# A change to a kernel

A Trainium2 kernel in raw Bass for eight cores. Each change is traced through the code before it is run; then its result is given, and at the end why.

## The inputs

The reference program's inputs, by name, type and shape, before any split over the cores:

~~~text
x: float32 [8, 128, 256]
ctx_2048: float32 [8, 128, 256]
mask_1xSxS2_ff0: float32 [1, 128, 128]
L0_xattn_Wq: float32 [256, 2048]
L0_xattn_bq: float32 [2048]
L0_xattn_Wk: float32 [256, 512]
L0_xattn_bk: float32 [512]
L0_xattn_Wv: float32 [256, 512]
L0_xattn_bv: float32 [512]
L0_xattn_Wo: float32 [2048, 256]
L0_xattn_qn_w: float32 [128]
L0_xattn_kn_w: float32 [128]
L0_ffn_gate_weight: float32 [32, 256]
L0_ffn_gate_up_proj: float32 [32, 192, 256]
L0_ffn_down_proj: float32 [32, 256, 96]
L1_xattn_wq: float32 [256, 256]
L1_xattn_bq: float32 [256]
L1_xattn_wkv: float32 [512, 256]
L1_xattn_bkv: float32 [512]
L1_xattn_wp: float32 [256, 256]
L1_xattn_bp: float32 [256]
L1_ffn_gate_w: float32 [1024, 256]
L1_ffn_gate_b: float32 [1024]
L1_ffn_val_w: float32 [1024, 256]
L1_ffn_val_b: float32 [1024]
L1_ffn_out_w: float32 [256, 1024]
L1_ffn_out_b: float32 [256]
~~~

## The kernel

This version passes the check below. Parts that the changes do not touch are left out, as marked.

~~~python
from contextlib import ExitStack
import concourse.bass as bass
from concourse import mybir
P = 128
BANK = 512
F32 = mybir.dt.float32
F32R = mybir.dt.float32r
BF16 = mybir.dt.bfloat16
ALU = mybir.AluOpType
ACT = mybir.ActivationFunctionType
AX_X = mybir.AxisListType.X
CORES = 8
B, S, D = 8, 128, 256
KC = D // P
NH0, NKV0, HD0 = 16, 4, 128
GH = NH0 // NKV0
NE, TOPK, INTER = 32, 8, 96
THRESHOLD = 0.8
EG = 4
NG = NE // EG
GW = EG * INTER
GT = GW // P
# ... lines 23 to 28 left out
HIDDEN = 4 * D
HALF = HIDDEN // 2
QUARTER = HIDDEN // 4
QUADRANT = 32
HP = QUADRANT // HD1
HT = HIDDEN // P
RND = 12582912.0
LN_EPS, RMS_EPS = 1e-5, 1e-6
WGU = 2 * KC * GW
WDN = GT * D
WM = WGU + WDN
LEAD = 3
AHEAD = 3
# ... lines 42 to 67 stand in the diff
""".split()
def build(nc, io, out):
    with ExitStack() as ctx:
        room = ctx
        def sb(name, shape, dt=F32):
            return room.enter_context(nc.sbuf_tensor(name, shape, dt))
        psum = ctx.enter_context(nc.psum_tensor("psum", [P, 8 * BANK], F32))
        bank = [psum[:, i * BANK:(i + 1) * BANK] for i in range(8)]
        s = {n: ctx.enter_context(nc.semaphore(n)) for n in SIGNALS}
        wq_in = [ctx.enter_context(nc.semaphore(f"wq_in{g}")) for g in range(NKV0)]
        wo_in = [ctx.enter_context(nc.semaphore(f"wo_in{g}")) for g in range(NKV0)]
        wm_in = [ctx.enter_context(nc.semaphore(f"wm_in{g}")) for g in range(NG)]
# ... lines 80 to 87 left out
        wm = sb("wm", [P, NG, WM])
        wf = sb("wf", [P, 3, KC * HIDDEN])
        bias1 = sb("bias1", [P, ROWS])
        ident = sb("ident", [P, P])
        ones = sb("ones", [P, P])
        pos_half = sb("pos_half", [P, 1])
        neg_half = sb("neg_half", [P, 4])
# ... lines 95 to 98 left out
        wsum = sb("wsum", [P, 3])
# ... lines 100 to 103 left out
        mv = sb("mv", [P, 4, 2])
        vpe = sb("vpe", [P, 4])
        rstd = sb("rstd", [P, 4])
        xn = sb("xn", [P, D])
        xn_t = sb("xn_t", [P, 2, KC, S])
        x1 = sb("x1", [P, D])
# ... lines 110 to 113 left out
        wkv0 = sb("wkv0", [P, 2, KC, NKV0 * HD0])
        wq_mask = sb("wq_mask", [P, NKV0 * KC * GH * HD0 + S])
        wq = wq_mask[:, 0:NKV0 * KC * GH * HD0].rearrange("p (g c n) -> p g c n", g=NKV0, c=KC)
        mask = wq_mask[:, NKV0 * KC * GH * HD0:]
        wo = sb("wo", [P, NH0, D])
# ... lines 119 to 129 left out
        sc = sb("sc", [P, 2, GH * S])
        nmax = sb("nmax", [P, NH0])
        prob = sb("prob", [P, 2, GH * S])
        rsum = sb("rsum", [P, NH0])
        rinv = sb("rinv", [P, NH0])
        probn = sb("probn", [P, 2, GH * S])
        p_t = sb("p_t", [P, 2, GH * S])
# ... lines 137 to 142 stand in the diff
        cum_inv = sb("cum_inv", [P, 1])
        active = sb("active", [P, TOPK])
        kept = sb("kept", [P, TOPK])
        kept_sum = sb("kept_sum", [P, 1])
# ... lines 147 to 159 stand in the diff
        whole = sb("whole", [P, D])
        centred = sb("centred", [P, D + 1])
        by_127 = sb("by_127", [P, D])
# ... lines 163 to 171 stand in the diff
        x4_t = sb("x4_t", [P, KC, S], BF16)
        unit = sb("unit", [P, 3])
        inv_unit = sb("inv_unit", [P, 1])
# ... lines 175 to 201 left out
        prob1 = sb("prob1", [P, NH1, S])
        p1_t = sb("p1_t", [P, 4, HB * S])
        pv1_t = sb("pv1_t", [P, 4, S])
# ... lines 205 to 216 stand in the diff
        hid_rnd = sb("hid_rnd", [P, HIDDEN])
        hid_t = sb("hid_t", [P, HT, S], BF16)
        y = sb("y", [P, D])
        SA, SB, TURN, QA, QB, PT, OT, ACC = 0, 7, 2, 4, 5, 6, 3, 1
# ... lines 221 to 226 left out
        s1_bank = (bank[4], bank[5], bank[6], bank[7])
        H_BANK = (0, 4, 5, 3)
        turned_quarter = lambda i: by_head(bank[H_BANK[i]][:, 0:QUARTER], QUARTER // P)
# ... lines 230 to 236 stand in the diff
            if g in SPLIT_DOWN:
                engine.wait_ge(s["h_split"], SPLIT_DOWN.index(g) + 1)
            else:
# ... lines 240 to 242 left out
        def down_place(g):
            if g < PAIRED:
                return wdh[:, :], wdl[:, :]
            i, half = divmod(g - PAIRED, 2)
            at = slice(half * WDN, (half + 1) * WDN)
# ... lines 248 to 250 left out
        heads = lambda g: slice(g * GH, (g + 1) * GH)
        @block.sync
        def _(sp):
            sp.dma_start(first[:, :], io["first"]).then_inc(s["first_in"], 16)
            sp.dma_start(wkv0[:, 0], io["wk0"]).then_inc(s["wk_in"], 16)
            for g in range(NKV0 - 1):
                sp.dma_start(wq[:, g], io["wq"][g]).then_inc(wq_in[g], 16)
            sp.dma_start(wq_mask[:, (NKV0 - 1) * KC * GH * HD0:], io["wq_mask"]).then_inc(wq_in[NKV0 - 1], 16)
            sp.dma_start(wf[:, 0, :], io["gate_w"]).then_inc(s["wf_in0"], 16)
            sp.dma_start(wkv0[:, 1], io["wv0"]).then_inc(s["wv_in"], 16)
            sp.dma_start(wf[:, 1, :], io["val_w"]).then_inc(s["wf_in1"], 16)
# ... lines 262 to 268 stand in the diff
            sp.dma_start(bias1[:, :], io["bias1"].partition_broadcast(P)).then_inc(s["bias1_in"], 16)
            sp.wait_ge(s["done"], 1)
            sp.dma_start(out, y[:, :]).then_inc(s["out_stored"], 16)
            sp.wait_ge(s["out_stored"], 16)
        @block.tensor
        def _(pe):
            def turn(to, src, n, signal):
                for c in range(n):
                    last = nc.tensor.transpose(to[:, c * P:(c + 1) * P], src[:, c * P:(c + 1) * P], ident[:, :])
# ... lines 278 to 283 left out
            pe.wait_ge(s["ident"], 2)
            pe.wait_ge(s["xn1"], 1)
            turn(bank[TURN], xn, KC, "x1_turned")
            pe.wait_ge(s["bk_in"], 16)
            nc.tensor.matmul(bank[SA], ones[:, :], bk_row[:, :], start=True, stop=False)
            keep_clock(WARM_KEYS, bank[QA])
            pe.wait_ge(s["first_in"], 16)
            pe.wait_ge(s["wk_in"], 16)
# ... lines 292 to 294 left out
            def queries(g):
                if g == 0:
                    pe.wait_ge(s["x1_kept"], 1)
# ... lines 298 to 389 left out
            def weight_sizes(to, first, end):
                pe.wait_ge(s["wsum"], end)
                nc.tensor.matmul(to[:, first:end], ones[:, :], wsum[:, first:end], start=True, stop=True).then_inc(s["gamma_made"], 1)
            out_projection(1, 0, GH)
            pe.wait_ge(s["scores_read"], NKV0)
# ... lines 395 to 400 left out
            pe.wait_ge(s["p_kept"], NKV0)
            for j in range(2):
                for r in range(KC):
                    for c in range(KC):
                        last = nc.tensor.transpose(bank[(SA, PT)[j]][:, c * D + r * P:c * D + (r + 1) * P],
                                                   wqp[:, j * KC + r, c * P:(c + 1) * P], ident[:, :])
                last.then_inc(s["wqp_turned"], 1)
            pe.wait_ge(s["xn2"], 1)
# ... lines 409 to 415 stand in the diff
                last = nc.tensor.matmul(bank[TURN][:, D:D + NE], xn_t[:, 1, c, :], gate_t[:, c, :], start=c == 0, stop=c == KC - 1)
            last.then_inc(s["logits"], 1)
            def gate_up(g):
                pe.wait_ge(wm_in[g], 16)
                if g == 0:
                    pe.wait_ge(s["o_kept"], NKV0)
# ... lines 422 to 425 left out
                if g == 2:
                    pe.wait_ge(s["gamma_ready"], 1)
                if g >= 3:
                    pe.wait_ge(s["weighed"], g - 2)
                if g >= LEAD:
                    pe.wait_ge(s["x_lo"], 1)
                    for half in range(2):
                        pe.wait_ge(s["wgu_lo"], 2 * (g - LEAD) + half + 1)
                        for c in range(KC):
                            at = slice((half * KC + c) * GW, (half * KC + c + 1) * GW)
# ... lines 436 to 442 left out
                for half in range(2):
                    for c in range(KC):
                        at = (half * KC + c) * GW
# ... lines 446 to 448 left out
            def turn_hidden(g):
# ... lines 450 to 459 left out
                turn(turned_bank(g), h0[:, g % 3], GT, "h_turned")
            def down(g):
                wait_kept(pe, g)
                to = bank[ACC][:, 0:D]
                if g not in SPLIT_DOWN:
# ... lines 465 to 471 stand in the diff
                    for t in range(GT):
                        high, low = (w[:, t * D:(t + 1) * D] for w in place)
                        h_high, h_low = (h[:, g % 2, t * P:(t + 1) * P] for h in (hh, hl))
                        nc.tensor.matmul(to, h_high, high, start=False, stop=False)
                        nc.tensor.matmul(to, h_high, low, start=False, stop=False)
                        last = nc.tensor.matmul(to, h_low, high, start=False, stop=g == NG - 1 and t == GT - 1)
                last.then_inc(s["down"], 1)
            for g in range(AHEAD):
                gate_up(g)
            for g in range(NG - AHEAD):
# ... lines 482 to 484 left out
                    turn_hidden(PAIRED + 1)
                down(g)
            for g in range(NG - AHEAD, NG):
# ... lines 488 to 494 stand in the diff
                for j in range(4):
                    nc.tensor.matmul(place(j, c), q1_bias[quadrant(j), c, :], kd[quadrant(j), c, :, :], start=True, stop=False)
# ... lines 497 to 506 stand in the diff
            for j in range(KC):
                if q1_bank[j] is bank[0]:
                    pe.wait_ge(s["gamma_ready"], 2)
# ... lines 510 to 512 left out
                last.then_inc(s["q1_made"], 1)
            def scores1(c):
# ... lines 515 to 517 left out
                last.then_inc(s["s1"], 1)
            def turn_probs1(j):
                for r in range(HB):
                    if j < 3 and r == 0:
                        pe.wait_ge(s["s1_exp"], j + 1)
                    if j == 3 and r % HP == 0:
                        pe.wait_ge(s["s1_exp"], j + 1 + r // HP)
                    last = nc.tensor.transpose(p1_bank[j][:, r * S:(r + 1) * S], prob1[:, j * HB + r, :], ident[:, :])
                last.then_inc(s["p1_turned"], 1)
            def attend1(j):
                if j < 3:
                    pe.wait_ge(s["p1_kept0"], j + 1)
                else:
                    pe.wait_ge(s["p1_kept1"], 1)
# ... lines 532 to 560 left out
            pe.wait_ge(s["o_ready"], 1)
            turn(bank[TURN], whole, KC, "o_turned")
            pe.wait_ge(s["o1_kept"], 1)
            pe.wait_ge(s["wp_split"], 2)
# ... lines 565 to 568 left out
            last.then_inc(s["out1"], 1)
# ... lines 570 to 573 left out
            nc.tensor.transpose(bank[UNITS][0:3 * QUADRANT, 0:P], units[:, :], ident[:, :]).then_inc(s["x4_turned"], 1)
            pe.wait_ge(s["x4_kept"], 1)
            pe.wait_ge(s["wf_ready"], 1)
            for half in range(2):
                at = slice(half * HALF, (half + 1) * HALF)
                for c in range(KC):
                    nc.tensor.matmul(s1_bank[half], x4_t[:, c, :], w_ffn[:, 0, c * HIDDEN:][:, at], start=c == 0, stop=False)
                if half == 0:
# ... lines 582 to 588 stand in the diff
                    pe.wait_ge(s["val_b_split"], 3)
                nc.tensor.matmul(s1_bank[2 + half], units_t[:, :], val_b[:, at], start=False, stop=True).then_inc(s["mm_val"], 1)
            keep_clock(WARM_HIDDEN, bank[TURN])
            for quarter, signal, n in ((0, "h_ready0", 1), (3, "h_ready1", 1), (1, "h_ready0", 2), (2, "h_ready0", 2)):
                pe.wait_ge(s[signal], n)
# ... lines 594 to 600 stand in the diff
                                            start=i == 0 and r == 0, stop=i == 3 and r == HT // 4 - 1)
            last.then_inc(s["ffn_out"], 1)
        @block.vector
        def _(dve):
            steps = [0]
            def chained(ins):
                steps[0] += 1
                ins.then_inc(s["chain"], 1)
                dve.wait_ge(s["chain"], steps[0])
            def moments(n, src):
                i = n - 1
                chained(nc.vector.bn_stats(stats[:, i, :], src))
                chained(nc.vector.bn_aggr(mv[:, i, :], stats[:, i, :]))
            def variance(n):
                i = n - 1
                nc.vector.tensor_scalar(vpe[:, i:i + 1], mv[:, i, 1:2], LN_EPS, None, ALU.add).then_inc(s[f"vpe{n}"], 1)
            def normed(n, src):
# ... lines 618 to 636 stand in the diff
            moments(1, x[:, :])
            variance(1)
            normed(1, x).then_inc(s["xn1"], 1)
            nc.vector.scalar_tensor_tensor(key_scale[:, :], cols[:, QN], float(HD0) ** 0.5, cols[:, KN], ALU.mult, ALU.mult
                                           ).then_inc(s["key_scale"], 1)
            dve.wait_ge(s["head_mask"], 3)
            nc.vector.tensor_reduce(pair_mask[:, :], head_mask[:, :].rearrange("p (i j) -> p j i", j=HP), AX_X, ALU.add
                                    ).then_inc(s["pair_mask"], 1)
            def key_sums():
                dve.wait_ge(s["keys0"], K_SQ)
                chained(nc.vector.tensor_reduce(k_sum[:, 0, :], by_head(k_sq[:, :], NKV0), AX_X, ALU.add))
                nc.vector.tensor_scalar(k_sum[:, 1, :], k_sum[:, 0, :], HD0 * RMS_EPS, None, ALU.add).then_inc(s["keys0"], 1)
            def scale_keys():
                dve.wait_ge(s["keys0"], K_NORM)
                nc.vector.tensor_tensor(by_head(k_scaled[:, :], NKV0), by_head(bank[SA], NKV0), spread(k_norm[:, :], HD0),
                                        ALU.mult).then_inc(s["keys0"], 1)
            def keep_queries(g):
                dve.wait_ge(s["q_made"], g + 1)
                nc.vector.tensor_tensor(by_head(q_t[:, g, :], GH), by_head(q_bank[g % 2], GH),
                                        spread(cols[:, g * GH:(g + 1) * GH], S), ALU.add).then_inc(s["q_kept"], 1)
            def query_sums(g):
                dve.wait_ge(s["ssq"], g + 1)
                nc.vector.tensor_scalar(q_eps[:, heads(g)], bank[TURN][:, D + g * GH:D + (g + 1) * GH], HD0 * RMS_EPS, None,
                                        ALU.add).then_inc(s["q_eps"], 1)
            def masked_scores(g):
                dve.wait_ge(s["scores"], g + 1)
                dve.wait_ge(s["q_norm"], g + 1)
                if g == 0:
                    dve.wait_ge(wq_in[NKV0 - 1], 16)
# ... lines 666 to 679 left out
            def scales_of_wqp():
                dve.wait_ge(s["wqp_in"], 16)
                for j in range(2):
                    last = nc.vector.tensor_reduce(w_amax[:, j * KC:(j + 1) * KC], wqp[:, j * KC:(j + 1) * KC, :], AX_X, ALU.max,
                                                   apply_absolute_value=True)
# ... lines 685 to 728 left out
            def gammas(n, at):
                dve.wait_ge(s["gamma_made"], n)
                chained(nc.vector.tensor_scalar(gamma[:, at], sums_of_wf[n - 1][:, at], 1.0 / (D * HIDDEN), 1e-5, ALU.mult, ALU.max))
                nc.vector.reciprocal(ginv[:, at], gamma[:, at]).then_inc(s["gamma_ready"], 1)
            def clipped_wf(j):
                dve.wait_ge(s["wf_raw"], j + 1)
                nc.vector.tensor_scalar(wf[:, j, :], wf[:, j, :], RND + 1.0, RND - 1.0, ALU.min, ALU.max).then_inc(s["wf_clipped"], 1)
            def ternary_wf(j):
# ... lines 737 to 743 stand in the diff
            chained(nc.vector.bn_stats(stats[:, 1, :], x1[:, :]))
            chained(nc.vector.bn_aggr(mv[:, 1, :], stats[:, 1, :]))
            nc.vector.tensor_scalar(xn[:, :], x1[:, :], mv[:, 1, 0:1], None, ALU.subtract).then_inc(s["xn2"], 1)
            nc.vector.tensor_scalar(vpe[:, 1:2], mv[:, 1, 1:2], LN_EPS, None, ALU.add).then_inc(s["vpe2"], 1)
# ... lines 748 to 756 stand in the diff
            dve.wait_ge(s["rstd2"], 1)
            chained(nc.vector.tensor_reduce(r_max[:, :], bank[TURN][:, D:D + NE], AX_X, ALU.max, negate=True))
            nc.vector.tensor_tensor(r_max[:, :], r_max[:, :], rstd[:, 1:2], ALU.mult).then_inc(s["r_max"], 1)
# ... lines 760 to 762 left out
            chained(nc.vector.tensor_tensor_scan(cum[:, 1:], top[:, :], top[:, :], 0.0, ALU.add, ALU.bypass))
            chained(nc.vector.reciprocal(cum_inv[:, :], cum[:, TOPK:]))
            chained(nc.vector.tensor_scalar(active[:, :], cum[:, 0:TOPK], cum_inv[:, 0:1], THRESHOLD, ALU.mult, ALU.is_lt))
# ... lines 766 to 776 left out
            def weighed_gate_times_up(g):
# ... lines 778 to 780 left out
                for e in range(EG):
                    at = slice(e * INTER, (e + 1) * INTER)
# ... lines 783 to 785 left out
            def low_gate_up(g, half):
                dve.wait_ge(s["wgu_hi"], 2 * (g - LEAD) + half + 1)
                at = slice(half * WGU // 2, (half + 1) * WGU // 2)
                nc.vector.tensor_tensor(wgl[:, g % 2, at], wm[:, g, at], wgh[:, g % 2, at].bitcast(F32), ALU.subtract
                                        ).then_inc(s["wgu_lo"], 1)
            def low_down(g):
                dve.wait_ge(s["wdn_hi"], SPLIT_DOWN.index(g) + 1)
                high, low = down_place(g)
                nc.vector.tensor_tensor(low, wm[:, g, WGU:], high.bitcast(F32), ALU.subtract).then_inc(s["wdn_lo"], 1)
# ... lines 795 to 821 left out
            weighed_gate_times_up(6)
            low_down(5)
            low_hidden(5)
# ... lines 825 to 835 stand in the diff
            for c in range(KC):
# ... lines 837 to 842 stand in the diff
                first = (0 if c else 4) + 2 * pair
                if n == 0:
                    for j in range(2):
                        two = psum[:, (first + j) * BANK:(first + j) * BANK + HP * S].rearrange("p (u k) -> p u k", u=HP)
                        nc.vector.tensor_reduce(nmax1[:, j * HP:(j + 1) * HP], two, AX_X, ALU.max, negate=True).then_inc(s["s1_max"], 1)
                    return
                four = psum[:, first * BANK:(first + 2) * BANK].rearrange("p (j u k) -> p j u k", j=2, u=4)[:, :, 0:HP]
                nc.vector.tensor_reduce(nmax1[:, n * HB:(n + 1) * HB].rearrange("p (j i) -> p j i", j=2), four, AX_X, ALU.max,
                                        negate=True).then_inc(s["s1_max"], 1)
            def keep_probs1(j):
                dve.wait_ge(s["p1_turned"], j + 1)
                nc.vector.tensor_copy(p1_t[:, j, :], p1_bank[j]).then_inc(s["p1_kept0"], 1)
            def keep_values1(j):
                dve.wait_ge(s["pv1"], j + 1)
                nc.vector.tensor_copy(pv1_t[:, j, :], p1_bank[j][:, 0:S]).then_inc(s["pv1_kept0"], 1)
            def weighted_values(pair):
                dve.wait_ge(s["pv1_turned"], pair + 1)
# ... lines 860 to 862 left out
                nc.vector.tensor_tensor(by_head(o1[:, pair * P:(pair + 1) * P], HALF1), part[:, :, 0:HD1], spread(rinv1[:, h], HD1),
                                        ALU.mult).then_inc(s["o1_made"], 1)
# ... lines 865 to 884 left out
            nc.vector.tensor_scalar(whole[:, :], o1_127[:, :], inv[:, 1:2], RND, ALU.mult, ALU.add).then_inc(s["o_ready"], 1)
# ... lines 886 to 906 left out
            floor = nc.vector.tensor_scalar(hid[:, HIDDEN + 1:], inv_unit[:, :], ratio[:, 0:1], 1e-5, ALU.mult, ALU.mult)
            ternary_wf(2)
            chained(floor)
            def hidden(half):
                dve.wait_ge(s["gate_silu"], half + 1)
                dve.wait_ge(s["mm_val"], half + 1)
                at = slice(half * HALF, (half + 1) * HALF)
# ... lines 914 to 936 left out
        def _(act):
# ... lines 938 to 953 left out
            def exps(g):
# ... lines 955 to 957 left out
                for r in range(GH):
                    h = g * GH + r
                    last = nc.scalar.activation(prob[:, g % 2, r * S:(r + 1) * S], sc[:, g % 2, r * S:(r + 1) * S], ACT.Exp,
                                                bias=nmax[:, h:h + 1], accum_out=rsum[:, h:h + 1])
                last.then_inc(s["exps"], 1)
            def keep_probs(g):
# ... lines 964 to 966 left out
                nc.scalar.activation(p_t[:, g % 2], bank[PT], ACT.Copy).then_inc(s["p_kept"], 1)
            def keep_out(g):
# ... lines 969 to 971 left out
                nc.scalar.activation(o_t[:, g % 2], bank[OT], ACT.Identity, bias=cols[:, BV0][:, g:g + 1]).then_inc(s["o_kept"], 1)
            keep_x(1)
            act.wait_ge(s["keys0"], K_MADE)
            nc.scalar.activation(k_sq[:, :], bank[SA], ACT.Square).then_inc(s["keys0"], 1)
# ... lines 976 to 979 left out
            def sizes(j):
                act.wait_ge(s[f"wf_in{j}"], 16)
                act.wait_ge(s["q_made"], 2 if j == 0 else NKV0)
                if j == 2:
# ... lines 984 to 990 stand in the diff
            exps(0)
            squares(3)
# ... lines 993 to 998 stand in the diff
            keep_probs(1)
            exps(3)
            keep_probs(2)
# ... lines 1002 to 1004 left out
            for c in range(KC):
                last = nc.scalar.activation(k1_t[:, c, :], bank[QA][:, c * S:(c + 1) * S], ACT.Identity, bias=cols[:, BK1][:, c:c + 1])
            last.then_inc(s["k1_kept"], 1)
# ... lines 1008 to 1013 stand in the diff
            keep_x(2)
            act.wait_ge(s["x2_kept"], 1)
            nc.scalar.activation(xh[:, :, :], xn_t[:, 1], ACT.Copy).then_inc(s["x_hi"], 1)
            for j in range(2):
                act.wait_ge(s["wqp_turned"], j + 1)
                nc.scalar.activation((wq_whole, wp_t)[j][:, :, :], by_head(bank[(SA, PT)[j]], KC), ACT.Copy).then_inc(s["wqp_kept"], 1)
            act.wait_ge(s["r_max"], 1)
            nc.scalar.activation(r_ex[:, 0:NE], bank[TURN][:, D:D + NE], ACT.Exp, bias=r_max[:, 0:1], scale=rstd[:, 1:2]).then_inc(s["ex"], 1)
            nc.scalar.activation(seen[:, 1:2], ident[:, 0:1], ACT.Silu)
            def silus(g):
# ... lines 1024 to 1026 left out
                nc.scalar.activation(silu[:, g % 2, :], gu_bank[g % 3][0][:, 0:GW], ACT.Silu, scale=rstd[:, 1:2]).then_inc(s["silu"], 1)
            def keep_hidden(g):
                act.wait_ge(s["h_turned"], g + 1)
                if g >= 2:
                    act.wait_ge(s["down"], g - 1)
                if g not in SPLIT_DOWN:
                    nc.scalar.activation(h0_t[:, g % 2, :], turned_bank(g)[:, 0:GW], ACT.Copy).then_inc(s["h_kept"], 1)
                else:
                    nc.scalar.activation(hh[:, g % 2, :], turned_bank(g)[:, 0:GW], ACT.Copy).then_inc(s["h_hi"], 1)
            def high_gate_up(g, half):
# ... lines 1037 to 1039 left out
                at = slice(half * WGU // 2, (half + 1) * WGU // 2)
                nc.scalar.activation(wgh[:, g % 2, at], wm[:, g, at], ACT.Copy).then_inc(s["wgu_hi"], 1)
            def high_down(g):
# ... lines 1043 to 1047 left out
                nc.scalar.activation(down_place(g)[0], wm[:, g, WGU:], ACT.Copy).then_inc(s["wdn_hi"], 1)
# ... lines 1049 to 1074 left out
            high_down(5)
            silus(7)
            keep_hidden(5)
# ... lines 1078 to 1086 stand in the diff
            nc.scalar.activation(x3_t[:, :, :], by_head(bank[TURN][:, 0:D], KC), ACT.Copy, bias=-RND).then_inc(s["x3_kept"], 1)
            raw_wf(2)
            def exps1(n):
                c, pair = divmod(n, 2)
                for r in range(HB):
                    if r % HP == 0:
                        act.wait_ge(s["s1_max"], r // HP + 1 if n == 0 else n + 2)
                    h = n * HB + r
                    src = score_bank[c][2 * pair + r // HP][:, r % HP * S:(r % HP + 1) * S]
                    last = nc.scalar.activation(prob1[:, h, :], src, ACT.Exp, bias=nmax1[:, h:h + 1])
                    if r == HB - 1 or n == 3 and r == HP - 1:
# ... lines 1098 to 1127 stand in the diff
                nc.scalar.activation(gate_s[:, half * HALF:(half + 1) * HALF], s1_bank[half], ACT.Silu, scale=unit[:, 0:1]
                                     ).then_inc(s["gate_silu"], 1)
            for half in range(2):
                at = slice(half * HALF, (half + 1) * HALF)
                act.wait_ge(s["hid_dve"], half + 1)
                nc.scalar.activation(hid_127[:, at], hid[:, at], ACT.Copy, scale=127.0).then_inc(s["hid_by_127"], 1)
# ... lines 1134 to 1137 left out
            for i, quarter in ((0, 0), (2, 1)):
                act.wait_ge(s["hid_turned"], i + 1)
                nc.scalar.activation(turned_place(quarter), turned_quarter(quarter), ACT.Copy, bias=-RND).then_inc(s["hid_kept1"], 1)
        @block.gpsimd
        def _(pool):
            nc.gpsimd.memset(ident[:, :], 0.0).then_inc(s["ident"], 1)
            nc.gpsimd.memset(pos_half[:, :], 0.5).then_inc(s["powers"], 1)
            nc.gpsimd.memset(neg_half[:, :], -0.5).then_inc(s["powers"], 1)
            pool.wait_ge(s["ident"], 1)
            nc.gpsimd.affine_select(out=ident[:, :], in_=ident[:, :], compare_op=ALU.not_equal, fill=1.0,
                                    base=0, pattern=[[-1, P]], channel_multiplier=1).then_inc(s["ident"], 1)
            def inverse_std(n):
                i = n - 1
                pool.wait_ge(s[f"vpe{n}"], 1)
                nc.gpsimd.tensor_tensor(rstd[:, i:i + 1], vpe[:, i:i + 1], neg_half[:, 0:1], ALU.pow).then_inc(s[f"rstd{n}"], 1)
# ... lines 1153 to 1164 left out
            def normed_probs(g):
# ... lines 1166 to 1168 left out
                nc.gpsimd.tensor_tensor(by_head(probn[:, g % 2], GH), by_head(prob[:, g % 2], GH), spread(rinv[:, heads(g)], S),
                                        ALU.mult).then_inc(s["probs"], 1)
            pool.wait_ge(s["keys0"], K_SUMS)
            nc.gpsimd.tensor_tensor(k_norm[:, :], k_sum[:, 1, :], neg_half[:, :], ALU.pow).then_inc(s["keys0"], 1)
# ... lines 1173 to 1180 left out
            def spread_keys(c):
                keys = k1_t[:, c, :].rearrange("p (o e) -> p o e", o=1).broadcast_to([P, HP, S])
                nc.gpsimd.tensor_tensor(kd[:, c], keys, spread(pair_mask[:, :], S), ALU.mult).then_inc(s["keys1"], 1)
            pool.wait_ge(s["first_in"], 16)
# ... lines 1185 to 1189 left out
            inverse_std(2)
            pool.wait_ge(s["gate_up"], 1)
            nc.gpsimd.memset(v1b[:, :], 1.0).then_inc(s["v1_ready"], 1)
            pool.wait_ge(s["weighed"], NG)
            nc.gpsimd.memset(units[:, :], 0.0).then_inc(s["units_zeroed"], 1)
            pool.wait_ge(s["bias1_in"], 16)
            pool.wait_ge(s["v1_kept"], 1)
# ... lines 1197 to 1219 stand in the diff
            nc.gpsimd.tensor_tensor(std4[:, :], squares4[:, 1:2], pos_half[:, :], ALU.pow).then_inc(s["std4"], 1)
            pool.wait_ge(s["x4_ready"], 2)
            nc.gpsimd.tensor_tensor(x3b[:, :], x3[:, :], bias1[:, BO], ALU.add).then_inc(s["x3_biased"], 1)
def lay_out(i):
    import numpy as np
    a = {n: np.asarray(w) for n, w in i.items()}
    def chunked(w):
        return w.reshape(-1, P, w.shape[1]).transpose(1, 0, 2)
    wq = chunked(a["L0_xattn_Wq"]).reshape(P, KC, NKV0, GH * HD0).transpose(2, 0, 1, 3)
    cols = np.concatenate([
        a["L0_xattn_bq"].reshape(NH0, HD0).T, a["L0_xattn_bv"].reshape(NKV0, HD0).T,
        a["L0_xattn_qn_w"][:, None], a["L0_xattn_kn_w"][:, None],
        a["L1_xattn_bq"].reshape(KC, P).T, a["L1_xattn_bkv"][:D].reshape(KC, P).T], axis=1)
    gu = a["L0_ffn_gate_up_proj"]
# ... lines 1234 to 1247 stand in the diff
    return [{**shared, "in_first": np.ascontiguousarray(first[b])} for b in range(CORES)]
def kernel(**inputs):
    import numpy as np
    import concourse.bacc as bacc
# ... lines 1252 to 1254 left out
    io = {n[3:]: nc.dram_tensor(n, w.shape, mybir.dt.from_np(w.dtype), kind="ExternalInput").ap() for n, w in maps[0].items()}
# ... lines 1256 to 1259 left out
~~~

## The check

Each version is built for the chip and then run in the instruction-level simulator with its race detector on. The run must end, and the outputs must be finite and agree with the reference within bounds. A version can fail by a data race, a semaphore race, a deadlock, NaN or inf, wrong values, a read of memory that it has not written, or a refusal by the build. The simulator fills memory that was never written with NaN and refuses most reads of bytes that still belong to an earlier tile.

## Change 1, to the kernel above

~~~diff
--- before.py
+++ after.py
@@ -42,26 +42,26 @@
 PAIRED = 4
 SPLIT_DOWN = (1, 3, 4, 5)
 WHOLE_DOWN = tuple(g for g in range(NG) if g not in SPLIT_DOWN)
-WARM_START, WARM_KEYS, WARM_QUERY, WARM_MAXIMA, WARM_NORM, WARM_PROBS, WARM_OUT, WARM_HIDDEN = 11, 1, 8, 1, 9, 2, 5, 10
+WARM_START, WARM_KEYS, WARM_QUERY, WARM_MAXIMA, WARM_NORM, WARM_PROBS, WARM_OUT, WARM_HIDDEN = 11, 1, 4, 1, 8, 2, 5, 10
 BQ0, BV0, QN, KN, BQ1, BK1 = (slice(a, a + n) for a, n in ((0, NH0), (16, NKV0), (20, 1), (21, 1), (22, KC), (24, KC)))
 COLS = 26
-BV1, BP, BG, BVAL, BO = (slice(a, a + n) for a, n in (
-    (0, D), (D, D), (2 * D, HIDDEN), (2 * D + HIDDEN, HIDDEN), (2 * D + 2 * HIDDEN, D)))
-ROWS = 3 * D + 2 * HIDDEN
+BV1, BP, BO = (slice(a, a + D) for a in (0, D, 2 * D))
+ROWS = 3 * D
+BG, BVAL = slice(0, HIDDEN), slice(HIDDEN, 2 * HIDDEN)
 K_MADE, K_SQ, K_SUMS, K_NORM, K_SCALED, K_TURNED, K_KEPT = range(1, 8)
 SIGNALS = """
-first_in bk_in wk_in wv_in wkv1_in wqp_in bias1_in wf_in0 wf_in1 wf_in2 out_stored
+first_in bk_in wk_in wv_in wkv1_in wqp_in bias1_in rows_in wf_in0 wf_in1 wf_in2 out_stored
 ident ones bk_zeroed head_mask powers key_scale
-vpe1 rstd1 xn1 x1_turned x1_kept vpe2 rstd2 xn2 x2_turned x2_kept vpe3 rstd3 std4
+vpe1 rstd1 xn1 x1_turned x1_kept vpe2 rstd2 xn2 x2_turned x2_kept rstd3 std4
 keys0 v_made v_kept
 q_made q_kept q_sq ssq q_eps q_norm scores scores_read maxima exps sums_inverted probs p_turned p_kept pv o_kept y0 x1_added
 logits r_max ex x_hi x_lo wgu_hi wgu_lo wdn_hi wdn_lo
 gate_up silu weighed h_turned h_hi h_split h_kept down
 k1_made k1_kept v1_made v1_kept v1_ready pair_mask keys1
 wqp_scale wqp_ready wqp_turned wqp_kept wp_split units_zeroed
-wsum gamma_made gamma_ready wf_raw wf_clipped wf_ready
-x3_scale x3_ready x3_turned x3_kept q1_made q1_kept0 q1_kept1 s1 s1_max s1_exp p1_turned p1_kept0 p1_kept1
-pv1 pv1_kept0 pv1_kept1 pv1_turned o1_made o1_by_127 o_ready o_turned o1_kept out1 x2_biased x3_added
+wsum gamma_made gamma_ready wf_raw wf_clipped wf_ready wf1_ready
+x2_summed x3_centred x3_by_127 x3_var x3_scale x3_ready x3_turned x3_kept q1_made q1_kept0 q1_kept1 s1 s1_max s1_exp p1_turned p1_kept0 p1_kept1
+pv1 pv1_kept0 pv1_kept1 pv1_turned o1_made o1_by_127 o_ready o_turned o1_kept out1 x3_added
 unit x4_centred x4_by_127 x4_var x4_ready x4_turned x4_kept mm_gate mm_val gate_b_split val_b_split gate_silu
 h_inv h_ready0 h_ready1 hid_dve hid_by_127 hid_turned hid_kept0 hid_kept1 ffn_out x3_biased done
 chain
@@ -137,6 +137,14 @@
         o_t = sb("o_t", [P, 2, GH * S])
         layer0.close()
         room = ctx
+        w_ffn = sb("w_ffn", [P, 3, KC * HIDDEN], BF16)
+        gate_b = sb("gate_b", [3 * QUADRANT, HIDDEN], F32R)
+        val_b = sb("val_b", [3 * QUADRANT, HIDDEN], F32R)
+        kd = sb("kd", [P, KC, HP, S])
+        q1_bias = sb("q1_bias", [P, KC, S])
+        gamma = sb("gamma", [P, 3])
+        ginv = sb("ginv", [P, 3])
+        ratio = sb("ratio", [P, 3])
         r_max = sb("r_max", [P, 1])
         top = sb("top", [P, TOPK])
         cum = sb("cum", [P, TOPK + 1])
@@ -147,13 +155,8 @@
         kept_inv = sb("kept_inv", [P, 2])
         find = sb("find", [P, TOPK])
         comb = sb("comb", [P, NE])
-        kd = sb("kd", [P, KC, HP, S])
         wq_whole = sb("wq_whole", [P, KC, D], BF16)
         wp_t = sb("wp_t", [P, KC, D])
-        q1_bias = sb("q1_bias", [P, KC, S])
-        gamma = sb("gamma", [P, 3])
-        ginv = sb("ginv", [P, 3])
-        w_ffn = sb("w_ffn", [P, 3, KC * HIDDEN], BF16)
         amax = sb("amax", [P, 4])
         scale = sb("scale", [P, 4])
         inv = sb("inv", [P, 4])
@@ -163,9 +166,11 @@
         squares4 = sb("squares4", [P, 2])
         x3_sum = sb("x3_sum", [P, 1])
         std4 = sb("std4", [P, 1])
-        ratio = sb("ratio", [P, 3])
         nmax1 = sb("nmax1", [P, NH1])
         rinv1 = sb("rinv1", [P, NH1])
+        x2 = sb("x2", [P, D])
+        x2_sum = sb("x2_sum", [P, 1])
+        squares3 = sb("squares3", [P, 2])
         x2b = sb("x2b", [P, D])
         x3 = sb("x3", [P, D])
         x3b = sb("x3b", [P, D])
@@ -205,12 +210,10 @@
         wp_hi = sb("wp_hi", [P, KC, D], F32R)
         wp_lo = sb("wp_lo", [P, KC, D], F32R)
         o1_127 = sb("o1_127", [P, D])
-        val_b = sb("val_b", [3 * QUADRANT, HIDDEN], F32R)
         attention1.close()
         room = ctx
         units = sb("units", [P, 3 * QUADRANT])
         units_t = sb("units_t", [3 * QUADRANT, P], F32R)
-        gate_b = sb("gate_b", [3 * QUADRANT, HIDDEN], F32R)
         gate_s = sb("gate_s", [P, HIDDEN])
         hid = sb("hid", [P, HIDDEN + 2])
         hid_127 = sb("hid_127", [P, HIDDEN])
@@ -230,7 +233,7 @@
         turned_place = lambda i: hid_t[:, i * HT // 4:(i + 1) * HT // 4, :]
         UNITS = 6
         sums_of_wf = (bank[SB], bank[0][:, 2 * S:])
-        val_row = wm[QUADRANT:QUADRANT + 1, 1, HIDDEN:2 * HIDDEN]
+        ffn_rows = wkv0[:, :, :, :].rearrange("p j c n -> p (j c n)")
         third = lambda a: a[QUADRANT:QUADRANT + 1]
         block = ctx.enter_context(nc.Block())
         def wait_kept(engine, g):
@@ -262,7 +265,7 @@
             sp.dma_start(wkv1_gate[:, :], io["wkv1"]).then_inc(s["wkv1_in"], 16)
             sp.dma_start(wqp[:, :, :], io["wqp"]).then_inc(s["wqp_in"], 16)
             for g in range(NKV0):
-                sp.dma_start(wo[:, heads(g), :], io["wo"][:, heads(g), :]).then_inc(wo_in[g], 16)
+                sp.dma_start(wo[:, heads(g), :], io["wo"][g]).then_inc(wo_in[g], 16)
             for g in range(NG):
                 sp.dma_start(wm[:, g, :], io["wm"][g]).then_inc(wm_in[g], 16)
             sp.dma_start(wf[:, 2, :], io["out_w"]).then_inc(s["wf_in2"], 16)
@@ -409,7 +412,6 @@
             pe.wait_ge(s["q_eps"], NKV0)
             turn(bank[TURN], xn, KC, "x2_turned")
             pe.wait_ge(s["x1_added"], 1)
-            nc.tensor.matmul(bank[ACC][:, 0:D], ident[:, :], x1[:, :], start=True, stop=False)
             pe.wait_ge(s["x2_kept"], 1)
             pe.wait_ge(s["wkv1_in"], 16)
             for c in range(KC):
@@ -465,7 +467,7 @@
                     for t in range(GT):
                         at = WGU + t * D
                         last = nc.tensor.matmul(to, h0_t[:, g % 2, t * P:(t + 1) * P], wm[:, g, at:at + D],
-                                                start=False, stop=g == NG - 1 and t == GT - 1)
+                                                start=g == 0 and t == 0, stop=g == NG - 1 and t == GT - 1)
                 else:
                     pe.wait_ge(s["wdn_lo"], SPLIT_DOWN.index(g) + 1)
                     place = down_place(g)
@@ -488,7 +490,6 @@
                 if g + 1 < NG:
                     turn_hidden(g + 1)
                 down(g)
-            weight_sizes(sums_of_wf[1], 2, 3)
             quadrant = lambda j: slice(j * QUADRANT, (j + 1) * QUADRANT)
             place = lambda j, c: score_bank[c][j][:, 0:HP * S]
             def biased_scores1(c):
@@ -497,10 +498,11 @@
             pe.wait_ge(s["keys1"], KC)
             biased_scores1(0)
             keep_clock(WARM_QUERY, bank[TURN])
+            weight_sizes(sums_of_wf[1], 2, 3)
             pe.wait_ge(s["x3_ready"], 1)
             turn(bank[TURN], whole, KC, "x3_turned")
             pe.wait_ge(s["x3_kept"], 1)
-            pe.wait_ge(s["x2_biased"], 1)
+            pe.wait_ge(s["x2_summed"], 1)
             nc.tensor.matmul(bank[ACC][:, 0:S], ones[:, :], diag[:, :], start=True, stop=True).then_inc(s["x3_turned"], 1)
             pe.wait_ge(s["x3_kept"], 2)
             pe.wait_ge(s["wqp_kept"], 2)
@@ -582,7 +584,7 @@
                     pe.wait_ge(s["x4_kept"], 2)
                     pe.wait_ge(s["gate_b_split"], 2)
                 nc.tensor.matmul(s1_bank[half], units_t[:, :], gate_b[:, at], start=False, stop=True).then_inc(s["mm_gate"], 1)
-                pe.wait_ge(s["wf_ready"], 2)
+                pe.wait_ge(s["wf1_ready"], KC * (half + 1))
                 for c in range(KC):
                     nc.tensor.matmul(s1_bank[2 + half], x4_t[:, c, :], w_ffn[:, 1, c * HIDDEN:][:, at], start=c == 0, stop=False)
                 if half == 0:
@@ -594,7 +596,7 @@
                 turn(bank[H_BANK[quarter]], hid_rnd[:, quarter * QUARTER:(quarter + 1) * QUARTER], QUARTER // P, "hid_turned")
             for i, (quarter, signal, n) in enumerate(((0, "hid_kept1", 1), (3, "hid_kept0", 1), (1, "hid_kept1", 2), (2, "hid_kept0", 2))):
                 pe.wait_ge(s[signal], n)
-                pe.wait_ge(s["wf_ready"], 3)
+                pe.wait_ge(s["wf_ready"], 2)
                 for r in range(HT // 4):
                     c = quarter * HT // 4 + r
                     last = nc.tensor.matmul(bank[ACC][:, 0:D], hid_t[:, c, :], w_ffn[:, 2, c * D:(c + 1) * D],
@@ -618,19 +620,19 @@
                 i = n - 1
                 dve.wait_ge(s[f"rstd{n}"], 1)
                 return nc.vector.tensor_scalar(xn[:, :], src[:, :], mv[:, i, 0:1], rstd[:, i:i + 1], ALU.subtract, ALU.mult)
-            def normed_and_quantised(src, floor):
+            def normed_and_quantised():
                 a = amax[:, 0:1]
-                moments(3, src)
-                ins = nc.vector.tensor_scalar(centred[:, 0:D], src, mv[:, 2, 0:1], None, ALU.subtract)
-                variance(3)
-                chained(ins)
-                chained(nc.vector.tensor_reduce(a, centred[:, 0:D], AX_X, ALU.max, apply_absolute_value=True))
-                chained(nc.vector.tensor_scalar(a, a, 1.0 / 127.0, floor * LN_EPS ** 0.5, ALU.mult, ALU.max))
+                nc.vector.scalar_tensor_tensor(x2[:, :], bank[ACC][:, 0:D], 1.0, x1[:, :], ALU.mult, ALU.add, accum_out=x2_sum[:, :]
+                                               ).then_inc(s["x2_summed"], 1)
+                dve.wait_ge(s["x2_summed"], 1)
+                nc.vector.tensor_scalar(centred[:, 0:D], x2[:, :], 256.0, x2_sum[:, 0:1], ALU.mult, ALU.subtract).then_inc(s["x3_centred"], 1)
+                dve.wait_ge(s["x3_centred"], 1)
+                chained(nc.vector.tensor_reduce(a, centred[:, :], AX_X, ALU.max, apply_absolute_value=True))
                 chained(nc.vector.reciprocal(inv[:, 0:1], a))
-                rounded = nc.vector.tensor_scalar(whole[:, :], centred[:, 0:D], inv[:, 0:1], RND, ALU.mult, ALU.add)
+                dve.wait_ge(s["x3_by_127"], 1)
+                nc.vector.tensor_scalar(whole[:, :], by_127[:, :], inv[:, 0:1], RND, ALU.mult, ALU.add).then_inc(s["x3_ready"], 1)
                 dve.wait_ge(s["rstd3"], 1)
-                nc.vector.tensor_scalar(scale[:, 0:1], a, rstd[:, 2:3], None, ALU.mult).then_inc(s["x3_scale"], 1)
-                return rounded
+                nc.vector.tensor_scalar(scale[:, 0:1], a, rstd[:, 2:3], 256.0 ** -1 / 127.0, ALU.mult, ALU.mult).then_inc(s["x3_scale"], 1)
             nc.vector.memset(ones[:, :], 1.0).then_inc(s["ones"], 1)
             nc.vector.memset(bk_row[:, :], 0.0).then_inc(s["bk_zeroed"], 1)
             dve.wait_ge(s["first_in"], 16)
@@ -737,7 +739,17 @@
                 dve.wait_ge(s["wf_clipped"], j + 1)
                 nc.vector.tensor_scalar(w_ffn[:, j, :], wf[:, j, :], RND, None, ALU.subtract).then_inc(s["wf_ready"], 1)
             gammas(1, slice(0, 2))
+            dve.wait_ge(s["gamma_ready"], 1)
+            nc.vector.tensor_tensor(ratio[:, 0:1], gamma[:, 0:1], ginv[:, 1:2], ALU.mult).then_inc(s["val_b_split"], 1)
+            nc.vector.tensor_scalar(ratio[:, 2:3], ginv[:, 0:1], 256.0 * 127.0, None, ALU.mult)
             keep_out(3)
+            dve.wait_ge(s["gate_b_split"], 1)
+            low_row = third(gate_b)
+            nc.vector.tensor_tensor(low_row, third(ffn_rows)[:, BG], low_row.bitcast(F32), ALU.subtract).then_inc(s["gate_b_split"], 1)
+            dve.wait_ge(s["val_b_split"], 2)
+            low_row = third(val_b)
+            nc.vector.scalar_tensor_tensor(low_row, third(ffn_rows)[:, BVAL], third(ratio)[:, 0:1], low_row.bitcast(F32), ALU.mult, ALU.subtract
+                                           ).then_inc(s["val_b_split"], 1)
             dve.wait_ge(s["y0"], NKV0)
             nc.vector.tensor_tensor(x1[:, :], x[:, :], bank[ACC][:, 0:D], ALU.add).then_inc(s["x1_added"], 1)
             dve.wait_ge(s["x1_added"], 1)
@@ -748,9 +760,6 @@
             def low_x():
                 dve.wait_ge(s["x_hi"], 1)
                 nc.vector.tensor_tensor(xl[:, :, :], xn_t[:, 1], xh[:, :, :].bitcast(F32), ALU.subtract).then_inc(s["x_lo"], 1)
-            dve.wait_ge(s["gamma_ready"], 1)
-            nc.vector.tensor_tensor(ratio[:, 0:1], gamma[:, 0:1], ginv[:, 1:2], ALU.mult).then_inc(s["val_b_split"], 1)
-            nc.vector.tensor_scalar(ratio[:, 2:3], ginv[:, 0:1], 256.0 * 127.0, None, ALU.mult)
             nc.vector.memset(r_ex[:, NE:], -1.0)
             nc.vector.memset(cum[:, 0:1], 0.0)
             dve.wait_ge(s["logits"], 1)
@@ -825,11 +834,9 @@
             weighed_gate_times_up(7)
             clipped_wf(1)
             ternary_wf(0)
-            ternary_wf(1)
+            chained(nc.vector.memset(centred[:, D:], 127.0 * 256.0 * 1e-8 * LN_EPS ** 0.5))
             dve.wait_ge(s["down"], NG)
-            x2 = bank[ACC][:, 0:D]
-            normed_and_quantised(x2, 1e-8).then_inc(s["x3_ready"], 1)
-            nc.vector.tensor_tensor(x2b[:, :], x2, bias1[:, BP], ALU.add).then_inc(s["x2_biased"], 1)
+            normed_and_quantised()
             gammas(2, slice(2, 3))
             dve.wait_ge(s["x3_turned"], 2)
             chained(nc.vector.tensor_copy(token_scale[:, :], bank[ACC][:, 0:S]))
@@ -837,6 +844,8 @@
                 dve.wait_ge(s["q1_made"], c + 1)
                 nc.vector.scalar_tensor_tensor(q1_t[:, c, :], q1_bank[c][:, 0:S], w_scale[:, c:c + 1], token_scale[:, :],
                                                ALU.mult, ALU.mult).then_inc(s[f"q1_kept{c}"], 1)
+            dve.wait_ge(s["bias1_in"], 16)
+            nc.vector.tensor_tensor(x2b[:, :], x2[:, :], bias1[:, BP], ALU.add)
             def largest1(n):
                 c, pair = divmod(n, 2)
                 dve.wait_ge(s["s1"], c + 1)
@@ -984,7 +993,7 @@
                     act.wait_ge(s["down"], 1)
                     own, src = wm[:, 0, 0:KC * HIDDEN], wf[:, j, :]
                 else:
-                    own, src = wq[:, j * KC:(j + 1) * KC], wf[:, j, :].rearrange("p (g c n) -> p g c n", g=KC, c=KC)
+                    own, src = wq[:, 0:KC], wf[:, j, :].rearrange("p (g c n) -> p g c n", g=KC, c=KC)
                 nc.scalar.activation(own, src, ACT.Abs, accum_out=wsum[:, j:j + 1]).then_inc(s["wsum"], 1)
             sizes(0)
             act.wait_ge(s["first_in"], 16)
@@ -993,6 +1002,8 @@
             exps(1)
             act.wait_ge(s["v_made"], 1)
             nc.scalar.activation(v[:, :], bank[ACC], ACT.Copy).then_inc(s["v_kept"], 1)
+            for j in range(3):
+                act.dma_start(ffn_rows[j * QUADRANT:j * QUADRANT + 1, :], io["ffn_rows"]).then_inc(s["rows_in"], 16)
             keep_probs(0)
             exps(2)
             keep_out(0)
@@ -1008,6 +1019,10 @@
             def raw_wf(j):
                 act.wait_ge(s["gamma_ready"], 2 if j == 2 else 1)
                 nc.scalar.activation(wf[:, j, :], wf[:, j, :], ACT.Copy, bias=RND, scale=ginv[:, j:j + 1]).then_inc(s["wf_raw"], 1)
+            act.wait_ge(s["rows_in"], 48)
+            nc.scalar.activation(gate_b[:, :], ffn_rows[0:3 * QUADRANT, BG], ACT.Copy).then_inc(s["gate_b_split"], 1)
+            act.wait_ge(s["val_b_split"], 1)
+            nc.scalar.activation(val_b[:, :], ffn_rows[0:3 * QUADRANT, BVAL], ACT.Copy, scale=ratio[0:3 * QUADRANT, 0:1]).then_inc(s["val_b_split"], 1)
             raw_wf(0)
             act.wait_ge(s["v1_made"], 1)
             nc.scalar.activation(v1[:, :], bank[QB][:, 0:D], ACT.Copy).then_inc(s["v1_kept"], 1)
@@ -1078,9 +1093,14 @@
             nc.scalar.activation(seen[:, 0:1], ident[:, 0:1], ACT.Exp)
             keep_hidden(6)
             keep_hidden(7)
-            act.wait_ge(s["bias1_in"], 16)
-            nc.scalar.activation(gate_b[:, :], bias1[0:3 * QUADRANT, BG], ACT.Copy).then_inc(s["gate_b_split"], 1)
             sizes(2)
+            act.wait_ge(s["down"], NG)
+            nc.scalar.activation(wp_hi[:, :, :], wp_t[:, :, :], ACT.Copy).then_inc(s["wp_split"], 1)
+            act.wait_ge(s["x2_summed"], 1)
+            nc.scalar.activation(xn[:, :], x2[:, :], ACT.Square, bias=x2_sum[:, 0:1], scale=-256.0, accum_out=squares3[:, 0:1]
+                                 ).then_inc(s["x3_var"], 1)
+            act.wait_ge(s["x3_centred"], 1)
+            nc.scalar.activation(by_127[:, :], centred[:, 0:D], ACT.Copy, scale=127.0).then_inc(s["x3_by_127"], 1)
             act.wait_ge(s["x3_scale"], 1)
             nc.scalar.activation(diag[:, :], ident[:, :], ACT.Copy, scale=scale[:, 0:1]).then_inc(s["x3_kept"], 1)
             act.wait_ge(s["x3_turned"], 1)
@@ -1098,30 +1118,35 @@
                         last.then_inc(s["s1_exp"], 1)
             for j in range(4):
                 exps1(j)
-            nc.scalar.activation(wp_hi[:, :, :], wp_t[:, :, :], ACT.Copy).then_inc(s["wp_split"], 1)
             act.wait_ge(s["p1_turned"], 4)
             nc.scalar.activation(p1_t[:, 3, :], p1_bank[3], ACT.Copy).then_inc(s["p1_kept1"], 1)
             for j in range(2, 4):
                 act.wait_ge(s["pv1"], j + 1)
                 nc.scalar.activation(pv1_t[:, j, :], p1_bank[j][:, 0:S], ACT.Copy).then_inc(s["pv1_kept1"], 1)
+            def ternary_piece(i):
+                c, half = i % KC, i // KC
+                at = slice(c * HIDDEN + half * HALF, c * HIDDEN + (half + 1) * HALF)
+                act.wait_ge(s["wf_clipped"], 2)
+                nc.scalar.activation(w_ffn[:, 1, at], wf[:, 1, at], ACT.Copy, bias=-RND).then_inc(s["wf1_ready"], 1)
             for n in range(1, 3):
                 at = slice((n - 1) * P, n * P)
                 act.wait_ge(s["o1_made"], n)
                 nc.scalar.activation(o1_127[:, at], o1[:, at], ACT.Copy, scale=127.0).then_inc(s["o1_by_127"], 1)
+                ternary_piece(n - 1)
             act.wait_ge(s["o_turned"], 1)
             nc.scalar.activation(o1_t[:, :, :], by_head(bank[TURN][:, 0:D], KC), ACT.Copy, bias=-RND).then_inc(s["o1_kept"], 1)
-            act.wait_ge(s["val_b_split"], 1)
-            nc.scalar.activation(val_b[:, :], bias1[0:3 * QUADRANT, BVAL], ACT.Copy, scale=ratio[0:3 * QUADRANT, 0:1]).then_inc(s["val_b_split"], 1)
             nc.scalar.activation(seen[:, 1:2], ident[:, 0:1], ACT.Silu)
             act.wait_ge(s["x3_added"], 1)
             nc.scalar.activation(hid_127[:, 0:D], x3[:, :], ACT.Square, bias=x3_sum[:, 0:1], scale=-256.0, accum_out=squares4[:, 0:1]
                                  ).then_inc(s["x4_var"], 1)
             act.wait_ge(s["x4_centred"], 1)
             nc.scalar.activation(by_127[:, :], centred[:, 0:D], ACT.Copy, scale=127.0).then_inc(s["x4_by_127"], 1)
+            ternary_piece(2)
             act.wait_ge(s["x4_turned"], 1)
             nc.scalar.activation(x4_t[:, :, :], by_head(bank[TURN][:, 0:D], KC), ACT.Copy, bias=-RND).then_inc(s["x4_kept"], 1)
             act.wait_ge(s["x4_turned"], 2)
             nc.scalar.activation(units_t[:, :], bank[UNITS][0:3 * QUADRANT, 0:P], ACT.Copy).then_inc(s["x4_kept"], 1)
+            ternary_piece(3)
             for half in range(2):
                 act.wait_ge(s["unit"], 1)
                 act.wait_ge(s["mm_gate"], half + 1)
@@ -1197,23 +1222,14 @@
             pool.wait_ge(s["v1_ready"], 1)
             values = by_head(v1b[:, :], NH1)[:, :, 0:HD1]
             nc.gpsimd.tensor_tensor(values, by_head(v1[:, :], NH1), by_head(bias1[:, BV1], NH1), ALU.add).then_inc(s["v1_ready"], 1)
-            inverse_std(3)
-            pool.wait_ge(s["x3_ready"], 1)
+            pool.wait_ge(s["x3_var"], 1)
+            nc.gpsimd.tensor_scalar(squares3[:, 1:2], squares3[:, 0:1], 256.0 ** -3, LN_EPS, ALU.mult, ALU.add).then_inc(s["x3_var"], 1)
+            pool.wait_ge(s["x3_var"], 2)
+            nc.gpsimd.tensor_tensor(rstd[:, 2:3], squares3[:, 1:2], neg_half[:, 0:1], ALU.pow).then_inc(s["rstd3"], 1)
             pool.wait_ge(s["rstd3"], 1)
-            pool.wait_ge(s["gate_b_split"], 1)
-            low_row = gate_b[QUADRANT:QUADRANT + 1, :]
-            nc.gpsimd.tensor_tensor(low_row, bias1[QUADRANT:QUADRANT + 1, BG], low_row.bitcast(F32), ALU.subtract
-                                    ).then_inc(s["gate_b_split"], 1)
-            pool.wait_ge(s["gate_b_split"], 2)
-            pool.wait_ge(s["val_b_split"], 1)
-            nc.gpsimd.tensor_scalar(val_row, third(bias1)[:, BVAL], third(ratio)[:, 0:1], None, ALU.mult).then_inc(s["gate_b_split"], 1)
-            pool.wait_ge(s["gate_b_split"], 3)
             pool.wait_ge(s["wp_split"], 1)
             nc.gpsimd.tensor_tensor(wp_lo[:, :, :], wp_t[:, :, :], wp_hi[:, :, :].bitcast(F32), ALU.subtract).then_inc(s["wp_split"], 1)
             pool.wait_ge(s["wp_split"], 2)
-            pool.wait_ge(s["val_b_split"], 2)
-            nc.gpsimd.tensor_tensor(third(val_b), val_row, third(val_b).bitcast(F32), ALU.subtract).then_inc(s["val_b_split"], 1)
-            pool.wait_ge(s["val_b_split"], 3)
             pool.wait_ge(s["x4_var"], 1)
             nc.gpsimd.tensor_scalar(squares4[:, 1:2], squares4[:, 0:1], 256.0 ** -3, LN_EPS, ALU.mult, ALU.add).then_inc(s["x4_var"], 1)
             pool.wait_ge(s["x4_var"], 2)
@@ -1234,14 +1250,15 @@
     inner = [w.reshape(NG, GW, KC, P).transpose(0, 3, 2, 1).reshape(NG, P, KC * GW) for w in (gu[:, :INTER], gu[:, INTER:])]
     down = a["L0_ffn_down_proj"].transpose(0, 2, 1).reshape(NG, GT, P, D).transpose(0, 2, 1, 3).reshape(NG, P, GT * D)
     shared = {
-        "wk0": chunked(a["L0_xattn_Wk"]), "wv0": chunked(a["L0_xattn_Wv"]), "wo": chunked(a["L0_xattn_Wo"]),
+        "wk0": chunked(a["L0_xattn_Wk"]), "wv0": chunked(a["L0_xattn_Wv"]), "wo": chunked(a["L0_xattn_Wo"]).reshape(P, NKV0, GH, D).transpose(1, 0, 2, 3),
         "wq": wq[:NKV0 - 1], "wq_mask": np.concatenate([wq[NKV0 - 1].reshape(P, -1), a["mask_1xSxS2_ff0"][0]], axis=1),
         "bk": a["L0_xattn_bk"][None], "wm": np.concatenate([*inner, down], axis=2),
         "wkv1": np.concatenate([chunked(w).reshape(P, -1) for w in (a["L1_xattn_wkv"].T, a["L0_ffn_gate_weight"].T)], axis=1),
         "wqp": np.concatenate([w.reshape(KC, P, D) for w in (a["L1_xattn_wq"], a["L1_xattn_wp"])]).transpose(1, 0, 2),
         "gate_w": chunked(a["L1_ffn_gate_w"].T).reshape(P, -1), "val_w": chunked(a["L1_ffn_val_w"].T).reshape(P, -1),
         "out_w": chunked(a["L1_ffn_out_w"].T).reshape(P, -1),
-        "bias1": np.concatenate([a["L1_xattn_bkv"][D:], a["L1_xattn_bp"], a["L1_ffn_gate_b"], a["L1_ffn_val_b"], a["L1_ffn_out_b"]]),
+        "bias1": np.concatenate([a["L1_xattn_bkv"][D:], a["L1_xattn_bp"], a["L1_ffn_out_b"]]),
+        "ffn_rows": np.concatenate([a["L1_ffn_gate_b"], a["L1_ffn_val_b"]])[None],
     }
     shared = {f"in_{n}": np.ascontiguousarray(w) for n, w in shared.items()}
     first = [np.concatenate([a["x"][b], chunked(a["ctx_2048"][b].T).reshape(P, -1), cols], axis=1) for b in range(CORES)]
~~~

### Trace

1. The hunks, in order.
- WARM counts change. `bias1` shrinks to 3*D and a `rows_in` signal is added. `vpe3` and `x2_biased` go; `wf1_ready`, `x2_summed`, `x3_centred`, `x3_by_127` and `x3_var` come.
- `w_ffn`, `gate_b`, `val_b`, `kd`, `q1_bias`, `gamma`, `ginv`, `ratio` move to the head of the space freed by `layer0.close()`. `x2`, `x2_sum`, `squares3` are new.
- `ffn_rows` is a view of `wkv0`. `wo` loads by `io["wo"][g]`.
- PE: the identity matmul on ACC goes and `down(0)` gets the start flag; `weight_sizes` moves; waits change to `x2_summed`, `wf1_ready`, `wf_ready` 2.
- DVE: x3 maths is rewritten; `ratio` and both low rows move early; `x2b` moves later.
- ACT: `sizes` junk target, three row DMAs, `gate_b`/`val_b`, `wp_hi` earlier, Square and by_127, `ternary_piece`.
- Pool: rstd for x3; bias work removed. Host layouts follow.

2. Layout. Do the moved tensors land on live layer-0 bytes? KC=2, HIDDEN=1024. From the start of `wkv0`, in KiB: `wkv0` 0–8, wq groups 8–12, 12–16, 16–20, 20–24, mask 24–24.5, wo 24.5–40.5. If the freed space begins there (lines 110 to 113 are left out), `w_ffn` is 0–12, `gate_b` 12–16, `val_b` 16–20, `kd` 20–22, `q1_bias` 22–23, and gamma, ginv, ratio sit just above 23. So `gate_b` covers wq group 1, `val_b` group 2 and the others group 3.

3. `sizes(1)` used to write junk to groups 2 and 3, now on `val_b`, `kd` and `q1_bias`. `own = wq[:, 0:KC]` moves it to 8–16. It waits `q_made` >= NKV0, so those queries are finished. ACT itself writes `gate_b` later over that junk, in strict FIFO. The bytes at 8–12 are overwritten by `ternary_wf(2)`, far behind wsum and gamma. Closed.

4. `kd` and `q1_bias` over wq group 3: the Pool writers are partly left out (1185 to 1189). `kd` needs `k1_t`, which ACT keeps after `exps(3)`, and group 3's scores follow its queries. `q1_bias` seems to stand behind the normed probabilities in Pool's program; the printed lines cannot fully show it. gamma is written after `gamma_made`, whose PE instruction follows `wait wsum`, and ACT reached wsum 2 only past `q_made` 4. Closed for gamma; no fault visible for `q1_bias`.

5. `ffn_rows`. DMA into `wkv0` follows `act.wait_ge(s["v_made"], 1)`. PE completes matmuls in order, so the key and value reads of `wkv0` are over. Three DMAs add 16 each; the only wait is 48. Each moves [1, 2048] into partitions 0, 32, 64, and the host array is `[None]` of 2048. ACT reads partitions 0 to 95: the other rows hold Wk and Wv, loaded on all partitions by `wk0` and `wv0`, hence finite. They meet `units`, memset to 0 with content expected at three columns, so they contribute 0. No NaN source.

6. Split counts. `gate_b_split`: ACT 1, DVE waits 1 and makes 2, PE waits 2. `val_b_split`: DVE ratio 1, ACT waits 1 and makes 2, DVE waits 2 and makes 3, PE waits 3. The low val row is bias*ratio − high, the old formula. Inputs and scalar all start at partition 32, so no quadrant mismatch. `w_ffn` later overwrites `ffn_rows`; `ternary_wf(0)` is on DVE behind both waits, and ACT's pieces wait `wf_clipped` 2, issued by DVE after its row reads.

7. Deadlock through the early DVE waits? DVE runs gammas(1), ratio (val_b_split 1), keep_out(3), then waits for ACT. ACT needs `rows_in` 48 and `val_b_split` 1, both available. keep_out(3) needs `p_kept` 4; keep_probs(3) is not printed and must be in 1002 to 1004, as keep_probs(2) stands right above and no later printed ACT line before this point makes it. No cycle.

8. ACC. `down(0)`: 0 is not in (1, 3, 4, 5), so the whole branch runs with `start=True` at t=0, clearing bits over the bank and overwriting. PE already waited `x1_added`, so DVE's read of the y0 sum is done. DVE adds x1 afterwards: one PSUM input, one SBUF input, legal. The next ACC writer, ones×diag, waits `x2_summed`; `x2b` now reads `x2` in SBUF. Closed.

9. `weight_sizes` moved behind `biased_scores1(0)`, whose groups stay open. Its start flag clears bank 0. From `first = (0 if c else 4)`, c=0 scores are in banks 4 to 7, so no open group is hit. wsum 3 comes from sizes(2), behind keep_hidden(7), which PE has passed. The user of bank 0 waits `gamma_ready` 2.

10. x3 maths. centred = 256·x2 − sum = 256(x2 − mean). The Square sum is 256³·var; times 256⁻³ plus eps, to power −0.5, gives rstd. whole = 127·centred/max + RND. scale = max·rstd/(256·127), equal to the old one. The floor column `centred[:, D:]` is memset and chained first, at 127·256·1e-8·√eps, the old floor in new units. Order: x2_summed, x3_centred, x3_by_127, x3_var 1 then 2, rstd3 are each incremented by the named producer and waited for.

11. ACT and Pool order here: ACT waits down NG, writes `wp_hi`, waits x2_summed; Pool makes rstd3, then waits wp_split 1, already made. No cycle. `wp_hi` sits in the attention room; down NG means PE has finished every MoE operand, and the ACT and DVE producers precede that. Is ACT's own `wp_t` write complete? PE waited on later ACT increments (the kept hidden groups) before down NG, and ACT is FIFO. `xn` as Square output: its PE transposes ended before `x2_kept`. Closed.

12. Ternary pieces. i=0,1 give half 0 of c=0,1; i=2,3 give half 1. PE waits 2, then 4. Pieces 0 and 1 come in the o1 loop, 2 and 3 before the silu loop, so half 1's wait is met without depending on that loop. `wf_ready` gets ternary_wf(0)=1 and ternary_wf(2)=2; PE waits 1 and 2. Copy with −RND on values RND±1 is exact.

13. Later room: without `gate_b`, `gate_s`, `hid` and `hid_127` move down 4 KiB. `hid_127` is first written after `x3_added`, which follows out1, so attention operands are dead. `units` keeps its place in its room.

14. Space: `bias1` loses 8 KiB, while `gate_b` and `val_b` add 8 KiB to the long-lived set and `x2` with its small tensors about 1 KiB. Growth is small. `wo` host shape is [4, P, 4, D], matching `wo[:, heads(g), :]`.

15. Forecast. No printed line yields a fault. The riskiest new access is reading 96 partitions of `ffn_rows` over old `wkv0`. It is closed by the `v_made` wait, the `rows_in` 48 wait and the earlier full loads. The remaining doubt is in unprinted placements: Pool's `q1_bias` write and the room order. A pass is expected.

Verdict before the run: it passes the check (chance of passing: 82 in 100).

### Result

The version failed with a data race.

~~~text
RaceCondition: Single-core race (core 0)
WRITE(gate_b) without proper synchronization with prior op WRITE(wq_mask) which is Activation instruction #35, but this WRITE is only synchronized with Activation instructions through #34.
Prior Instruction I-1101 : ACT Activation wait:S[q_made]>=4 out=[dt.float32@wq_mask_set:[[4224, 128], [1, 2048]], dt.float32@wsum_set+1:[[3, 128], [1, 1]]] in=[dt.float32@wf_set+2048:[[6144, 128], [1, 2048]], 0, 1, 0] func=ActivationFunctionType.Abs  update:S[wsum]++1
Current Instruction I-1109 : ACT Activation wait:S[rows_in]>=48 out=[dt.float32r@gate_b_set:[[1024, 96], [1, 1024]]] in=[dt.float32@wkv0_set:[[2048, 96], [1, 1024]], 0, 1, 0] func=ActivationFunctionType.Copy  update:S[gate_b_split]++1
~~~

## Trying a fix

The prior line is `sizes(1)` on ACT, instruction #35: its `ACT.Abs` output goes to `wq_mask` and raises `wsum`. The current line is the ACT copy into `gate_b`, after `rows_in` >= 48; its waits cover ACT only through #34. By the layout of steps 2 and 3, the changed target `wq[:, 0:KC]` spans 8 to 16 KiB and the moved `gate_b` 12 to 16. Step 3 saw the overlap but closed it by ACT's FIFO. Issue order is not completion, and `rows_in` counts DMAs that do not depend on #35. The target line sets it off: 16 to 24 had missed `gate_b`. `sizes(0)` and `sizes(1)` make `wsum` 2, so ACT has to wait for that count before `gate_b`. Restoring the target would hit `val_b`, `kd` and `q1_bias`. The `val_b` copy and `w_ffn` writes already follow `gammas(1, ...)`.

~~~diff
--- before.py
+++ after.py
@@ -1021,4 +1021,5 @@
                 nc.scalar.activation(wf[:, j, :], wf[:, j, :], ACT.Copy, bias=RND, scale=ginv[:, j:j + 1]).then_inc(s["wf_raw"], 1)
             act.wait_ge(s["rows_in"], 48)
+            act.wait_ge(s["wsum"], 2)
             nc.scalar.activation(gate_b[:, :], ffn_rows[0:3 * QUADRANT, BG], ACT.Copy).then_inc(s["gate_b_split"], 1)
             act.wait_ge(s["val_b_split"], 1)
~~~

The wait counts the completion increment of #35 itself, so the copy into `gate_b` is ordered after the junk write. Both counted increments precede it in ACT's program and the third, from `sizes(2)`, follows it, so no deadlock or semaphore race should come. No count or space total changes. The risk left is a second race behind the first: early `wp_hi`, the moved tensors over old weights, or Pool's `q1_bias`, whose lines are partly left out. Chance of passing: 82 in 100.

The patched version passed the check.

The run confirms that observing `wsum` 2 before the `gate_b` copy satisfies the check, which reports no second fault; the patched version was not run on a chip. The patch cures the fault. It keeps all of the change. The copy could also stand behind a wait for `gamma_ready` 1.

## Why change 1 failed

The rule comes from the message: an ACT write over bytes that ACT wrote earlier needs an observed completion of the earlier write. In the passing kernel `gate_b` was laid out in a later room, and its copy followed `keep_hidden(7)`, far behind the sums that PE takes after `wsum`. Chip harm is unclear: the Trainium skill calls the ScalarE queue strict FIFO but has back-to-back ACTIVATEs overlap by about 93 ns.

The trace in hindsight. Step 3 went wrong at "ACT itself writes `gate_b` later over that junk, in strict FIFO". The Trainium skill's FIFO statement is about the queue, and its VectorE page warns that same-engine order without a semaphore does not make a read-after-write safe.

The printed code would have shown the gap: `then_inc(s["wsum"], 1)` is the completion signal of the junk write, and no printed wait ahead of the `gate_b` copy leads back to it, while the next copy waits `val_b_split` 1, which does. Step 2's overlap of `gate_b` with wq group 1 agrees with the reported pair.

Step 11 also says FIFO for `wp_t`, but there `down` NG stands behind later ACT increments that PE observed, so a completion is seen; the patched version leaves that part unchanged. Step 15's "No printed line yields a fault" is therefore false too; it ranked the `ffn_rows` read as riskiest and did not list this write.

To carry over. When a change moves a scratch output or a buffer so that two ACT or DVE writes of one engine share bytes, find the wait that observes the first write's own completion increment, an increment on a later compute instruction of that engine, or a chain behind either, or an explicit drain of that engine, before the second; queue order alone did not satisfy this check. The matmuls of one accumulation group on one row tile are another case: the kernel issues many of them into one bank with no wait between them and passes.
